# A change to a kernel

A Trainium2 kernel in raw Bass. Each change is traced through the code before it is run; then its result is given, and at the end why.

## The inputs

From the reference program:

~~~python
kernel_name = 'mk_decoder_postln_d1_seqx_r4_e786a2'
~~~

The reference program's inputs, by name, type and shape:

~~~text
x: float32 [16, 256, 256]
ctx_1024: float32 [16, 256, 256]
L0_attn_qkv_w: float32 [768, 256]
L0_attn_qkv_b: float32 [768]
L0_attn_proj_w: float32 [256, 256]
L0_attn_proj_b: float32 [256]
L0_xattn_Wq: float32 [256, 256]
L0_xattn_bq: float32 [256]
L0_xattn_Wk: float32 [256, 256]
L0_xattn_bk: float32 [256]
L0_xattn_Wv: float32 [256, 256]
L0_xattn_bv: float32 [256]
L0_ffn_gate_w: float32 [16, 256]
L0_ffn_w_gate_up: float32 [16, 256, 256]
L0_ffn_w_down: float32 [16, 128, 256]
L0_ffn_shared_w_gate: float32 [704, 256]
L0_ffn_shared_w_up: float32 [704, 256]
L0_ffn_shared_w_down: float32 [256, 704]
L0_ffn_shared_gate_w: float32 [1, 256]
~~~

## The kernel

This version passes the check below. Parts that the changes do not touch are left out, as marked.

~~~python
from contextlib import ExitStack
import numpy as np
import concourse.bass as bass
from concourse import mybir
P = 128
ALU = mybir.AluOpType
ACT = mybir.ActivationFunctionType
AX = mybir.AxisListType
F32 = mybir.dt.float32
F32R = mybir.dt.float32r
I32 = mybir.dt.int32
NB = 16
# ... lines 13 to 15 left out
HD = D // H
TT = N // P
KC = D // P
TILES = NB * TT
GH = 4
GROUPS = H // GH
HALF = H // 2
# ... lines 23 to 27 left out
E = 16
NR = E + 2
BLOCKS = 2 * NB * N // P + E - 1
CLEAR = -(-BLOCKS // NB)
LOG_P = P.bit_length() - 1
FF = 704
FC = -(-FF // P)
FF_PAD = FC * P
# ... lines 36 to 48 left out
class Pipeline:
    def __init__(self, first, loop0, loop1, last, users, count=NB):
        self.first, self.loop0, self.loop1, self.last, self.users, self.count = first, loop0, loop1, last, users, count
# ... lines 52 to 56 left out
        before = sum(0 <= i + u[2] < self.count for i in range(self.first, upto) for u in mine)
# ... lines 58 to 60 left out
    def steps(self, eng, body, shorter=0):
# ... lines 62 to 64 left out
        if loop1 > self.loop0:
            with eng.Fori(0, (loop1 - self.loop0) // 2) as j:
# ... lines 67 to 70 left out
def product(pe, out, lhs, rhs, chunks=KC):
    todo = [(c, l, r) for c in range(chunks) for l, r in ((0, 0), (1, 0), (0, 1))]
    for n, (c, l, r) in enumerate(todo):
        last = pe.matmul(out, lhs(l, c), rhs(r, c), start=(n == 0), stop=(n == len(todo) - 1))
# ... lines 75 to 77 left out
def self_attention(nc, a, heads_dram, stacks_dram, ident, expert_rows, w_sgu, w_sdn, low):
# ... lines 79 to 82 left out
    with ExitStack() as ctx:
        def sb(name, shape, dt=F32):
            return ctx.enter_context(nc.sbuf_tensor(name, [P] + shape, dt))
        def sem(name):
            return ctx.enter_context(nc.semaphore(name))
# ... lines 88 to 152 left out
        GU_PIECES, S_PIECES, S_FIRST = KC * 3, KC * 3 + FC // 2, 2
# ... lines 154 to 163 left out
        def spread(name, lo, hi):
            return a[name].rearrange("(o n) -> o n", o=1)[:, lo:hi].broadcast_to([P, hi - lo])
        block = ctx.enter_context(nc.Block())
        @block.sync
        def _(sp):
# ... lines 169 to 180 left out
            def parts_out(b, kind, parts, order, done):
                for slot, part in enumerate(order):
# ... lines 183 to 338 left out
        def _(act):
# ... lines 340 to 357 left out
            def step(i):
                p, s, t, x = i + 2, i, i - 1, i - 2
                if s.inside():
                    if s.n == 0:
                        act.wait_ge(rows_zero, 1)
                    act.dma_start(expert_rows.rearrange("(k p) d -> p k d", p=P)[:, s.n * CLEAR:(s.n + 1) * CLEAR, :],
                                  no_rows[:].unsqueeze(1).broadcast_to([P, CLEAR, D])).then_inc(rows_cleared, 16)
# ... lines 365 to 402 left out
        def _(dve):
            dve.wait_ge(weights_hi, KC + 1)
            for c in range(KC):
                hi = w_qkv[:, 0, c, 0:2 * D].bitcast(F32).rearrange("p (o d s) -> p o d s", d=HD, s=HALF)
                dve.tensor_tensor(w_qkv[:, 1, c, 0:2 * D].rearrange("p (o d s) -> p o d s", d=HD, s=HALF),
                                  by_dim(w_raw[:, c, 0:2 * D]), hi, ALU.subtract)
            dve.tensor_tensor(w_qkv[:, 1, :, 2 * D:3 * D], w_raw[:, :, 2 * D:3 * D], w_qkv[:, 0, :, 2 * D:3 * D].bitcast(F32),
                              ALU.subtract).then_inc(weights_lo, 1)
# ... lines 411 to 421 left out
            def table(v, tile):
                return v[:, tile].unsqueeze(2).broadcast_to([P, 2, KC, P])
            def rotate(out, src, tile):
                o, s, w, h = columns(out), columns(src), table(sin_e, tile), P // 2
                dve.tensor_tensor(o[:, :, :, 0:h], s[:, :, :, h:P], w[:, :, :, 0:h], ALU.mult)
                return dve.tensor_tensor(o[:, :, :, h:P], s[:, :, :, 0:h], w[:, :, :, h:P], ALU.mult)
            def times_cos(out, src, tile):
                return dve.tensor_tensor(columns(out), columns(src), table(cos_e, tile), ALU.mult)
            dve.wait_ge(tables_in, 5 * 16)
            for tile in range(TT):
                for wide, thin in ((cos_e, cos_t), (sin_e, sin_t)):
                    dve.tensor_copy(wide[:, tile].rearrange("p q (d s) -> p q d s", s=HALF),
                                    thin[:, tile].unsqueeze(3).broadcast_to([P, 2, HD, HALF])).then_inc(bias_step, 1)
# ... lines 435 to 437 left out
            for tile in range(TT):
# ... lines 439 to 441 left out
                dve.tensor_tensor(roped_b[:, tile], roped_b[:, tile], t2[:, 0], ALU.add).then_inc(bias_step, 1)
# ... lines 443 to 446 left out
            def lo_of(i, name, hl, hi_done, b):
                dve.wait_ge(hi_done, b.n + 1)
                bank = fetch(i, name)
                dve.tensor_tensor(hl[:, 1], bank.rearrange("p (c t) -> p c t", c=KC), hl[:, 0].bitcast(F32),
                                  ALU.subtract).then_inc(read[BANK[name]], 1)
# ... lines 452 to 457 left out
            def step(i):
                p, s, x = i + 2, i, i - 2
                for n in range(H):
                    if s.inside():
# ... lines 462 to 469 left out
                        dve.tensor_reduce(neg_m[c][:, :, row], ps_s[n % 2].rearrange("p (t k) -> p t k", t=TT),
                                          AX.X, ALU.max, negate=True).then_inc(max_done, 1)
# ... lines 472 to 475 left out
                    if n == 7 and p.inside():
# ... lines 477 to 479 left out
                        dve.tensor_tensor(v_aug[p.n % VS][:, :, :, 0:HD], bank.rearrange("p (t h d) -> p t h d", t=TT, d=HD),
                                          v_b.rearrange("p (h d) -> p h d", d=HD).unsqueeze(1).broadcast_to([P, TT, H, HD]),
                                          ALU.add).then_inc(read[BANK["V"]], 1)
# ... lines 483 to 488 left out
        def _(pool):
# ... lines 490 to 492 left out
            def step(i):
                p = i + 2
                if p.inside():
                    pool.wait_ge(x_hi, p.n + 1)
                    pool.tensor_tensor(x_hl[:, 1], xT[p.par][:], x_hl[:, 0].bitcast(F32), ALU.subtract).then_inc(x_lo, 1)
                    for tile in range(TT):
                        pool.wait_ge(read[BANK[f"QK{tile}"]], use(i, f"QK{tile}"))
                        pool.tensor_tensor(t1[:, tile], t1[:, tile], t2[:, tile], ALU.add).then_inc(rope_b, 1)
# ... lines 501 to 503 left out
                        pool.tensor_tensor(t1[:, tile], t1[:, tile], roped_b[:, tile], ALU.add).then_inc(roped, 1)
                j = i.n - S_FIRST - 1
                if 0 <= j < S_PIECES:
                    pool.wait_ge(s_hi, j + 1)
                    pool.tensor_tensor(shared_part(1, j), s_raw[j % 2][:], shared_part(0, j).bitcast(F32), ALU.subtract
                                       ).then_inc(s_lo, 1)
            pipe.steps(pool, step)
def cross_attention(nc, a, heads_dram, x2_all, x2T_hl, logits, ident):
# ... lines 512 to 515 left out
    with ExitStack() as ctx:
        def sb(name, shape, dt=F32):
            return ctx.enter_context(nc.sbuf_tensor(name, [P] + shape, dt))
        def sem(name):
            return ctx.enter_context(nc.semaphore(name))
# ... lines 521 to 542 left out
        mv = sb("mv", [2, TT, 2])
        var_e = sb("var_e", [2, TT])
        rstd = sb("rstd", [2, TT])
# ... lines 546 to 600 left out
        def spread(name):
            return a[name].rearrange("(o n) -> o n", o=1).broadcast_to([P, D])
        def one(ap, b, how):
# ... lines 604 to 606 left out
        def _(sp):
# ... lines 608 to 611 left out
            def load(b):
# ... lines 613 to 616 left out
                for t in range(TT):
                    sp.dma_start(heads[b.par][:, t], one(heads_in_dram, b, "o r d w -> r (o d) w")[t * P:(t + 1) * P, 0:HD + 1]
                                 ).then_inc(heads_in[b.par], 16)
                sp.dma_start(cT[b.par][:], cT_dram[:, :, bass.ds(b.n * N, N)]).then_inc(cT_in[b.par], 16)
                sp.dma_start(xr[b.par][:], one(x_dram, b, "o p t d -> p (o t) d")).then_inc(xr_in[b.par], 16)
# ... lines 622 to 709 left out
        def _(act):
# ... lines 711 to 722 left out
            def step(i):
# ... lines 724 to 731 left out
                if b.inside():
# ... lines 733 to 737 left out
                    for q in range(TT):
                        last = act.activation(p2[:, q, :], out[:, q * N:(q + 1) * N], ACT.Exp, bias=neg_m2[:, q:q + 1],
# ... lines 740 to 744 left out
                if s.inside():
# ... lines 746 to 749 left out
                    for e in range(KC):
                        last = act.activation(xk_f[:, e, :], out[:, e * N:(e + 1) * N], ACT.Identity, bias=xk_b[:, e:e + 1])
# ... lines 752 to 758 left out
                    for e in range(KC):
                        last = act.activation(xq_f[:, e, :], out[:, e * N:(e + 1) * N], ACT.Identity,
                                              bias=xq_b[:, e:e + 1], scale=float(D) ** -0.5)
# ... lines 762 to 769 left out
        def _(dve):
            dve.memset(minus_half[:], -0.5).then_inc(consts, 1)
            dve.wait_ge(tables_in, 4 * 16)
            dve.tensor_scalar(xq_b[:], xq_b[:], float(D) ** -0.5, None, ALU.mult).then_inc(consts, 1)
            for n, (_, dst, raw) in enumerate(staged):
                dve.wait_ge(weights_hi, n + 1)
                dve.tensor_tensor(dst[:, 1], raw, dst[:, 0].bitcast(F32), ALU.subtract).then_inc(weights_lo, 1)
# ... lines 777 to 779 left out
            def lo_of(i, name, hl, hi_done, b):
                dve.wait_ge(hi_done, b.n + 1)
                out = fetch(i, name)
                dve.tensor_tensor(hl[:, 1], out.rearrange("p (c t) -> p c t", c=KC), hl[:, 0].bitcast(F32),
                                  ALU.subtract).then_inc(read[bank[name]], 1)
            def norm_stats(which, v, b):
# ... lines 786 to 790 left out
                for q in range(TT):
                    last = dve.bn_aggr(mv[:, which, q, :], stats[:, which, q, :])
                last.then_inc(mv_done[which], 1)
            def norm_apply(which, v, b, done):
                dve.wait_ge(rstd_done[which], b.n + 1)
                dve.wait_ge(mv_done[which], b.n + 1)
                for q in range(TT):
                    dve.tensor_scalar(v[:, q, :], v[:, q, :], mv[:, which, q, 0:1], rstd[:, which, q:q + 1],
                                      ALU.subtract, ALU.mult).then_inc(done, 1)
            def heads_normed(b):
                dve.wait_ge(heads_in[b.par], 16 * TT * (b.turn + b.c // 2 + 1))
                dve.reciprocal(rec[:], heads[b.par][:, :, HD, :]).then_inc(rec_done, 1)
# ... lines 803 to 805 left out
                for t in range(TT):
                    last = dve.tensor_tensor(att[:, t].rearrange("p (d w) -> p d w", w=HD), heads[b.par][:, t, 0:HD, :],
                                             rec[:, t].unsqueeze(1).broadcast_to([P, HD, HD]), ALU.mult)
                last.then_inc(att_done, 1)
            def step(i):
# ... lines 811 to 815 left out
                if b.inside():
                    if b.least(1):
                        dve.wait_ge(read[bank["S2"]], use(i - 1, "S2"))
                    dve.tensor_reduce(neg_m2[:], fetch(i, "S2").rearrange("p (t k) -> p t k", t=TT), AX.X, ALU.max,
                                      negate=True).then_inc(max2_done, 1)
                if s.inside():
                    dve.wait_ge(xb_done, s.n + 1)
                    dve.tensor_tensor(x1[s.par][:], fetch(i, "PJ").rearrange("p (t d) -> p t d", t=TT), xb[:],
                                      ALU.add).then_inc(read[bank["PJ"]], 1)
                    dve.wait_ge(read[bank["PJ"]], use(i, "PJ"))
                    norm_stats(0, x1[s.par], s)
                if b.inside():
                    dve.wait_ge(read[bank["S2"]], use(i, "S2"))
                    dve.reciprocal(rec2[:], sum2[:]).then_inc(rec2_done, 1)
# ... lines 830 to 833 left out
                if b.inside():
# ... lines 835 to 838 left out
                    for q in range(TT):
                        last = dve.scalar_tensor_tensor(out=x2[:, q, :], in0=out[:, q * D:(q + 1) * D],
                                                        scalar=rec2[:, q:q + 1], in1=x1[b.par][:, q, :],
                                                        op0=ALU.mult, op1=ALU.add)
# ... lines 843 to 845 left out
                if s.inside():
                    lo_of(i, "X1T", x1_hl, x1_hi, s)
                    dve.tensor_tensor(xv[:], fetch(i, "XV").rearrange("p (t d) -> p t d", t=TT),
                                      xv_b[:].unsqueeze(1).broadcast_to([P, TT, D]), ALU.add).then_inc(read[bank["XV"]], 1)
# ... lines 850 to 856 left out
                if s.inside():
# ... lines 858 to 860 left out
                    dve.tensor_tensor(xq_hl[:, 1], xq_f[:], xq_hl[:, 0].bitcast(F32), ALU.subtract).then_inc(xq_lo, 1)
# ... lines 862 to 865 left out
        def _(pool):
            def norm_root(which, b):
# ... lines 868 to 871 left out
                pool.tensor_scalar(var_e[:, which], mv[:, which, :, 1], EPS, None, ALU.add).then_inc(var_done[which], 1)
                pool.wait_ge(var_done[which], b.n + 1)
                pool.tensor_tensor(rstd[:, which], var_e[:, which], minus_half[:], ALU.pow).then_inc(rstd_done[which], 1)
            def step(i):
                s, b = i, i - 1
                if s.inside():
                    pool.wait_ge(c_hi, s.n + 1)
                    pool.tensor_tensor(c_hl[:, 1], cT[s.par][:], c_hl[:, 0].bitcast(F32), ALU.subtract).then_inc(c_lo, 1)
# ... lines 880 to 882 left out
                    pool.tensor_tensor(xb[:], xr[s.par][:], pj_b[:].unsqueeze(1).broadcast_to([P, TT, D]), ALU.add).then_inc(xb_done, 1)
# ... lines 884 to 886 left out
                if s.inside():
                    pool.wait_ge(xk_hi, s.n + 1)
                    pool.tensor_tensor(xk_hl[:, 1], xk_f[:], xk_hl[:, 0].bitcast(F32), ALU.subtract).then_inc(xk_lo, 1)
            pool.wait_ge(tables_in, 4 * 16)
            pool.wait_ge(consts, 1)
            pipe.steps(pool, step)
def back_end(nc, a, logits, x2_all, x2T_hl, w_sgu, w_sdn, low, xs, ys, out, ident):
    GROUP = 512
# ... lines 895 to 905 stand in the diff
    PAIRS = TILES // 2
    with ExitStack() as ctx:
        def sb(name, shape, dt=F32):
            return ctx.enter_context(nc.sbuf_tensor(name, [P] + shape, dt))
        def sem(name):
            return ctx.enter_context(nc.semaphore(name))
        used = [0]
        def in_low(columns):
            used[0] += columns
            return low[:, used[0] - columns:used[0]]
        w_gu = sb("w_gu", [E, 2, KC, 2 * P], F32R)
        w_dn = sb("w_dn", [E, 2, D], F32R)
        pos = sb("pos", [2, TILES], I32)
        block_expert = sb("block_expert", [BLOCKS], I32)
        w_top = sb("w_top", [2, TILES])
        w_shared = in_low(TILES)
        tri = in_low(P)
        ones = in_low(P)
        falling = in_low(E)
        blocks = in_low(BLOCKS)
        top1 = in_low(TILES)
        top2 = in_low(TILES)
        first = in_low(TILES)
        count_i = sb("count_i", [E], I32)
        room = sb("room", [E])
        end = [sb(f"end{p}", [E]) for p in range(2)]
        ended = in_low(BLOCKS)
        gap = in_low(TILES)
        gap_exp = in_low(TILES)
        gate_exp = in_low(TILES)
        xg = [sb(f"xg{p}", [2, KC, GROUP], F32R) for p in range(2)]
        hid = [in_low(GROUP) for p in range(2)]
        hid_hl = [sb(f"hid_hl{p}", [2, GROUP], F32R) for p in range(2)]
        rows = [in_low(2 * D).rearrange("p (k d) -> p k d", k=2) for p in range(RING4)]
        stats = [in_low(6) for p in range(4)]
# ... lines 941 to 946 stand in the diff
        hit, rest, one1, one2, both, upto0, upto1, ranks = (
            on_down(n).rearrange("p (t e) -> p t e", e=E) for n in range(8))
        upto = [upto0, upto1]
        before = on_down(8, 3)[:, 0:BLOCKS * E].rearrange("p (b e) -> p b e", e=E)
        held = [on_down(HELD_AT + 2 * g, 2).rearrange("p (q d) -> p q d", d=D) for g in range(HELD)]
        moved = [w_gu[:, t // 2, t % 2].rearrange("p c n -> p (c n)").bitcast(F32).rearrange("p (k d) -> p k d", k=2)
                 for t in range(TILES)]
        xe = [row[:, 0, :] for row in rows]
# ... lines 955 to 961 left out
        ps_before = ps_gate[RANKS_AT % 2].rearrange("p (t e) -> p t e", e=E)
        ps_total = ps_up[RANKS_AT % 2].rearrange("p (t e) -> p t e", e=E)
# ... lines 964 to 967 left out
        routed = sem("routed")
        consts_set = sem("consts_set")
        gap_ready = sem("gap_ready")
        exps_done = sem("exps_done")
# ... lines 972 to 974 left out
        placed = sem("placed")
# ... lines 976 to 984 left out
        y_read = sem("y_read")
# ... lines 986 to 994 left out
        heT_full = sem("heT_full")
        heT_hi = sem("heT_hi")
        heT_lo = sem("heT_lo")
        ye_full = sem("ye_full")
        ye_done = sem("ye_done")
        added = sem("added")
        summed = sem("summed")
        stats_done = sem("f_stats_done")
# ... lines 1003 to 1008 stand in the diff
        xT_dram = x2T_hl.rearrange("q (c p) t -> p q c t", p=P)
        out_dram = out.rearrange("(t p) d -> p t d", p=P)
        xs_dram = xs.rearrange("(k p) d -> k p d", p=P)
        ys_dram = ys.rearrange("(k p) d -> k p d", p=P)
        gu_dram = a["w_gate_up"].rearrange("e (c p) n -> e p c n", p=P)
        dn_dram = a["w_down"].rearrange("e p n -> p e n")
        PIECES = E + E // 2
        def piece_source(n):
            return gu_dram[n] if n < E else dn_dram[:, 2 * (n - E):2 * (n - E) + 2, :]
        def piece(r, n):
            return w_gu[:, n, r] if n < E else w_dn[:, 2 * (n - E):2 * (n - E) + 2, r, :]
        def tile(t):
            return x2_all[:, t, :]
        def expert_steps(eng, body, ahead=0, before=None):
# ... lines 1023 to 1026 left out
                    before(turn, steps)
                for c in steps:
                    body(Step(turn, c, BY))
            run(0, range(start))
            with eng.Fori(0, turns) as j:
                run(j, range(start, start + BY))
            run(0, range(start + BY * turns, BLOCKS + 3 + ahead))
        SENT = 32 * TILES // RING4
        def sent(t):
# ... lines 1036 to 1041 stand in the diff
            return BY // RING4 * k.turn + k.c // RING4 + 1
        block = ctx.enter_context(nc.Block())
        @block.sync
        def _(sp):
            def load_group(g):
                if g >= 2:
                    sp.wait_ge(up_full, FC * (g - 1))
                for part in range(2):
                    sp.dma_start(xg[g % 2][:, part].bitcast(F32), xT_dram[:, part, :, g * GROUP:(g + 1) * GROUP]
                                 ).then_inc(xg_in[g % 2], 16)
            def load_raw(lo, hi):
                for n in range(lo, hi):
# ... lines 1054 to 1056 left out
            load_group(0)
            load_group(1)
            for dst, src in ((tri, a["tri"]), (falling, a["falling"]), (blocks, a["blocks"])):
                sp.dma_start(dst[:], src).then_inc(consts_in, 16)
            load_raw(0, 4)
            load_group(2)
            load_raw(4, 8)
            load_group(3)
            load_raw(8, 20)
# ... lines 1066 to 1072 stand in the diff
            def load_block(k):
                if k.least(RING4):
                    sp.wait_ge(xeT_full, k.n - RING4 + 1)
                sp.dma_start(xe[k.c % RING4][:], xs_dram[bass.ds(k.n, 1)].rearrange("o p d -> p (o d)")
                             ).then_inc(xe_in[k.c % RING4], 16)
            def step(k):
                if k.static and k.n == 0:
                    for b in range(RING4 - 1):
                        load_block(Step(0, b, BY))
                if there(k + 3):
                    load_block(k + 3)
                y = k - 4
                if there(y) and y.least(0):
                    sp.wait_ge(ye_done, y.n + 1)
# ... lines 1087 to 1092 stand in the diff
                sp.dma_start(out_dram[:, t, :], tile(t)).then_inc(out_done, 16)
            sp.wait_ge(out_done, 16 * TILES)
        @block.tensor
        def _(pe):
            def group(k):
                return 2 * k.turn + k.c // FC
            def hidden(k):
                f, buf = k.c % FC, k.c // FC % 2
                if f == 0:
                    pe.wait_ge(xg_in[buf], 32 * (k.turn + k.c // FC // 2 + 1))
                if k.least(2):
                    pe.wait_ge(silu_done, k.n - 1)
                if k.static and k.n == RANKS_AT:
# ... lines 1106 to 1112 left out
            def down(k):
                f = k.c % FC
                if f == 0 and k.least(FC):
                    pe.wait_ge(y_read, GT * group(k))
                pe.wait_ge(hid_lo, k.n + 1)
                for q in range(GT):
                    for n, (l, r) in enumerate(((0, 0), (1, 0), (0, 1))):
                        last = pe.matmul(ps_y[q][:, 0:D], hid_hl[k.c % 2][:, l, q * P:(q + 1) * P],
                                         w_sdn[:, r, f, :], start=(f == 0 and n == 0), stop=(f == FC - 1 and n == 2))
                if f == FC - 1:
                    last.then_inc(y_full, 1)
            def rank_counts():
# ... lines 1125 to 1127 left out
                pe.wait_ge(silu_done, RANKS_AT - 1)
                pe.wait_ge(hid_done, RANKS_AT - 1)
                pe.matmul(ps_before, tri[:], both, start=True, stop=True).then_inc(counted, 1)
                pe.matmul(ps_total, ones[:], both, start=True, stop=True).then_inc(counted, 1)
            def chunk(c, turn=0):
                k = Step(turn, c, 2 * FC)
                hidden(k)
                if k.least(1):
                    down(k - 1)
            for c in range(RANKS_AT):
                chunk(c)
# ... lines 1139 to 1148 stand in the diff
            pe.wait_ge(raw_lo, PIECES)
            expert = {}
            def load_experts(turn, steps):
                expert.clear()
                c0, c1 = max(steps[0] - 3, 0), min(steps[-1], BLOCKS)
                _, values = nc.values_load_multi_w_load_instructions(
                    block_expert[0:1, bass.ds(BY * turn + c0, c1 - c0)], engines=[mybir.EngineType.PE], min_val=0, max_val=E - 1,
                    skip_runtime_bounds_check_because="routing clamps the ids to 0 .. E - 1 on the chip")
# ... lines 1157 to 1190 left out
            hidden(Step(0, FIRST_LATE))
            for c in range(FIRST_LATE + 1, CHUNKS):
                chunk(c)
            down(Step(0, CHUNKS - 1))
        @block.scalar
        def _(act):
            def silu(c):
                act.wait_ge(gate_full, c + 1)
                if c >= 2:
                    act.wait_ge(hid_lo, c - 1)
                act.activation(hid[c % 2][:], ps_gate[c % 2][:, :], ACT.Silu).then_inc(silu_done, 1)
            def hi(c):
                act.wait_ge(hid_done, c + 1)
                if c >= 2:
                    act.wait_ge(up_full, c)
                act.copy(hid_hl[c % 2][:, 0], hid[c % 2][:]).then_inc(hid_hi, 1)
            def split(n):
                if n >= PIECES:
                    return
                act.wait_ge(raw_in[n % RING4], 16 * (n // RING4 + 1))
                if n == E:
                    act.wait_ge(placed, 1)
                    act.wait_ge(held_added, GT * HELD)
                act.copy(piece(0, n), rows[n % RING4][:]).then_inc(raw_hi, 1)
            def chunks(lo, hi_):
                for c in range(lo, hi_):
                    silu(c)
# ... lines 1218 to 1224 stand in the diff
                    if c >= SPLIT_AT:
                        split(2 * (c - SPLIT_AT) + 1)
            chunks(0, FIRST_LATE)
            def step(k):
                if there(k):
                    act.wait_ge(xeT_full, k.n + 1)
                    if k.least(2):
                        act.wait_ge(gu_full, k.n - 1)
# ... lines 1233 to 1235 left out
                    act.wait_ge(gu_full, b.n + 1)
                    if b.least(2):
                        act.wait_ge(heT_full, b.n - 1)
                    act.activation(he[b.c % 2][:], ps_gu[b.c % 2][:, 0:P], ACT.Silu).then_inc(he_silu, 1)
                b = k - 2
                if b.least(0) and there(b):
                    act.wait_ge(heT_full, b.n + 1)
                    if b.least(2):
# ... lines 1244 to 1250 stand in the diff
                return v[:].unsqueeze(2).broadcast_to([P, TILES, E])
            expert_logits = logits[:, :, 0:E]
            fall = falling[:].unsqueeze(1).broadcast_to([P, TILES, E])
            def best():
                dve.wait_ge(consts_in, 3 * 16)
                dve.tensor_reduce(top1[:], expert_logits, AX.X, ALU.max).then_inc(routed, 1)
                dve.wait_ge(routed, 1)
                dve.tensor_tensor(hit, expert_logits, each(top1), ALU.is_equal).then_inc(routed, 1)
                dve.wait_ge(routed, 2)
                dve.tensor_tensor(hit, hit, fall, ALU.mult).then_inc(routed, 1)
                dve.wait_ge(routed, 3)
                dve.tensor_reduce(first[:], hit, AX.X, ALU.max).then_inc(routed, 1)
                dve.wait_ge(routed, 4)
                dve.tensor_tensor(one1, fall, each(first), ALU.is_equal).then_inc(routed, 1)
            def second_best():
                dve.wait_ge(routed, 5)
                dve.scalar_tensor_tensor(out=rest, in0=one1, scalar=-3.0e38, in1=expert_logits, op0=ALU.mult,
                                         op1=ALU.add).then_inc(routed, 1)
                dve.wait_ge(routed, 6)
                dve.tensor_reduce(top2[:], rest, AX.X, ALU.max).then_inc(routed, 1)
                dve.wait_ge(routed, 7)
                dve.tensor_tensor(gap[:], top2[:], top1[:], ALU.subtract).then_inc(gap_ready, 1)
                dve.tensor_tensor(hit, rest, each(top2), ALU.is_equal).then_inc(routed, 1)
            def chosen():
                dve.wait_ge(routed, 8)
                dve.tensor_tensor(hit, hit, fall, ALU.mult).then_inc(routed, 1)
                dve.wait_ge(routed, 9)
                dve.tensor_reduce(first[:], hit, AX.X, ALU.max).then_inc(routed, 1)
                dve.wait_ge(routed, 10)
                dve.tensor_tensor(one2, fall, each(first), ALU.is_equal).then_inc(routed, 1)
                dve.wait_ge(routed, 11)
                dve.tensor_tensor(both, one1, one2, ALU.add).then_inc(both_ready, 1)
            def counts():
                dve.wait_ge(counted, 2)
# ... lines 1285 to 1310 stand in the diff
                dve.tensor_copy(count_i[:], at[:, TILES - 1]).then_inc(routed, 1)
                dve.wait_ge(routed, n + 2)
                dve.tensor_scalar(count_i[:], count_i[:], P - 1, None, ALU.add).then_inc(routed, 1)
                dve.wait_ge(routed, n + 3)
                dve.tensor_scalar(count_i[:], count_i[:], LOG_P, None, ALU.logical_shift_right).then_inc(routed, 1)
                dve.wait_ge(routed, n + 4)
# ... lines 1317 to 1323 stand in the diff
                    step, src, dst = 1 << n, end[n % 2], end[1 - n % 2]
                    dve.wait_ge(routed, ROOMS + n)
# ... lines 1326 to 1352 stand in the diff
            def hold(g):
                dve.wait_ge(y_full, g + 1)
                for q in range(GT):
                    dve.tensor_scalar(held[g][:, q, :], ps_y[q][:, 0:D], w_shared[:, GT * g + q:GT * g + q + 1], None,
                                      ALU.mult).then_inc(y_read, 1)
            def add_held(g):
                rows_sent(g)
                dve.wait_ge(y_read, GT * (g + 1))
                for q in range(GT):
                    t = GT * g + q
                    dve.tensor_tensor(tile(t), tile(t), held[g][:, q, :], ALU.add).then_inc(held_added, 1)
            def outputs(g):
                dve.wait_ge(y_full, g + 1)
                rows_sent(g)
                for q in range(GT):
                    t = GT * g + q
                    dve.scalar_tensor_tensor(out=tile(t), in0=ps_y[q][:, 0:D], scalar=w_shared[:, t:t + 1], in1=tile(t),
                                             op0=ALU.mult, op1=ALU.add).then_inc(y_read, 1)
            def lo(n):
                if n < PIECES:
                    dve.wait_ge(raw_hi, n + 1)
                    dve.tensor_tensor(piece(1, n), rows[n % RING4][:], piece(0, n).bitcast(F32), ALU.subtract).then_inc(raw_lo, 1)
            def gated(c):
                dve.wait_ge(silu_done, c + 1)
                dve.wait_ge(up_full, c + 1)
                dve.tensor_tensor(hid[c % 2][:], hid[c % 2][:], ps_up[c % 2][:, :], ALU.mult).then_inc(hid_done, 1)
# ... lines 1379 to 1384 stand in the diff
                    lo(2 * (c - SPLIT_AT))
# ... lines 1386 to 1419 stand in the diff
                if there(k):
                    dve.wait_ge(xeT_hi, k.n + 1)
                    dve.tensor_tensor(xeT_hl[k.c % 2][:, 1], ps_xeT[k.c % 2][:, 0:D].rearrange("p (c t) -> p c t", c=KC),
                                      xeT_hl[k.c % 2][:, 0].bitcast(F32), ALU.subtract).then_inc(xeT_lo, 1)
                b = k - 1
                if b.least(0) and there(b):
                    dve.wait_ge(he_silu, b.n + 1)
                    dve.tensor_tensor(he[b.c % 2][:], he[b.c % 2][:], ps_gu[b.c % 2][:, P:2 * P], ALU.mult).then_inc(he_done, 1)
                b = k - 2
                if b.least(0) and there(b):
                    dve.wait_ge(heT_hi, b.n + 1)
                    dve.tensor_tensor(heT_hl[b.c % 2][:, 1], ps_heT[b.c % 2][:, 0:P], heT_hl[b.c % 2][:, 0].bitcast(F32),
                                      ALU.subtract).then_inc(heT_lo, 1)
                b = k - 3
                if b.least(0) and there(b):
                    dve.wait_ge(ye_full, b.n + 1)
                    if b.least(RING4):
                        dve.wait_ge(ye_out[b.c % RING4], 16 * uses(b) - 16)
                    dve.tensor_copy(ye[b.c % RING4][:], ps_ye[b.c % 2][:, 0:D]).then_inc(ye_done, 1)
            expert_steps(dve, step)
            def combine(m):
                pair = (2 * m, 2 * m + 1)
                for t in pair:
                    dve.wait_ge(rows_moved[t % RING4], fetched(t))
                for k, done in ((0, added), (1, summed)):
                    for t in pair:
                        if k:
                            dve.wait_ge(added, t + 1)
                        dve.scalar_tensor_tensor(out=tile(t), in0=moved[t][:, k, :], scalar=w_top[:, k, t:t + 1], in1=tile(t),
                                                 op0=ALU.mult, op1=ALU.add).then_inc(done, 1)
                for t in pair:
                    dve.wait_ge(summed, t + 1)
                    apart(dve, met)
                    dve.bn_stats(stats[t % 4][:], tile(t)).then_inc(stats_done, 1)
                if m >= 2:
                    dve.wait_ge(rstd_done, m - 1)
                for t in pair:
# ... lines 1457 to 1486 stand in the diff
            pool.memset(minus_half[:], -0.5).then_inc(consts_set, 1)
            pool.wait_ge(consts_set, 2)
            pool.wait_ge(placed, 1)
            for t in range(TILES):
                if t >= RING4:
                    pool.wait_ge(rows_moved[t % RING4], sent(t - RING4))
                for k in range(2):
                    pool.indirect_dma_start(out=xs, out_offset=bass.IndirectOffsetOnAxis(ap=pos[:, k, t:t + 1], axis=0),
                                            in_=tile(t), in_offset=None).then_inc(rows_moved[t % RING4], 16)
            for p in range(RING4):
                pool.wait_ge(ye_out[p], 16 * ((BLOCKS - p + RING4 - 1) // RING4))
            def gather(m):
                for t in (2 * m, 2 * m + 1):
                    if t >= RING4:
                        pool.wait_ge(rows_moved[t % RING4], fetched(t - RING4))
                    for k in range(2):
                        pool.indirect_dma_start(out=moved[t][:, k, :], out_offset=None, in_=ys,
                                                in_offset=bass.IndirectOffsetOnAxis(ap=pos[:, k, t:t + 1], axis=0)
# ... lines 1505 to 1510 stand in the diff
                pool.tensor_tensor(rstd[m % 2][:], var_e[m % 2][:], minus_half[:], ALU.pow).then_inc(rstd_done, 1)
            for m in range(PAIRS):
                gather(m)
                if m >= 3:
                    root(m - 3)
            for m in range(PAIRS - 3, PAIRS):
                root(m)
def layer(nc, a, out):
# ... lines 1519 to 1525 left out
    with ExitStack() as ctx:
# ... lines 1527 to 1531 left out
        w_sdn = sb("w_sdn", [2, FC, D], F32R)
        self_attention(nc, a, heads, stacks, ident, xs, w_sgu, w_sdn, low)
        logits = sb("logits", [TILES, NR])
        x2_all = sb("x2_all", [TILES, D])
        cross_attention(nc, a, heads, x2_all, x2T_hl, logits, ident)
        back_end(nc, a, logits, x2_all, x2T_hl, w_sgu, w_sdn, low, xs, ys, out, ident)
def host_arrays(v):
    f = {k: np.ascontiguousarray(x) for k, x in v.items()}
    out = {
# ... lines 1541 to 1553 left out
        "routerT": np.ascontiguousarray(np.concatenate(
            [f["L0_ffn_gate_w"], f["L0_ffn_shared_gate_w"], np.zeros((P - E - 1, D), np.float32)]).T),
# ... lines 1556 to 1560 left out
    scale = np.array([HD ** -0.5, 1.0], np.float32)[None, :, None]
    out["cos"] = np.ascontiguousarray(np.cos(angle)[:, None, :] * scale)
    out["sin"] = np.ascontiguousarray((np.sin(angle) * sign)[:, None, :] * scale)
# ... lines 1564 to 1572 left out
    out["falling"] = np.tile(np.arange(E, 0, -1, dtype=np.float32), (P, 1))
# ... lines 1574 to 1585 left out
~~~

## The check

Each version is built for the chip and then run in the instruction-level simulator with its race detector on. The run must end, and the outputs must be finite and agree with the reference within bounds. A version can fail by a data race, a semaphore race, a deadlock, NaN or inf, wrong values, a read of memory that it has not written, or a refusal by the build. The simulator fills memory that was never written with NaN and refuses most reads of bytes that still belong to an earlier tile.

## Change 1, to the kernel above

~~~diff
--- before.py
+++ after.py
@@ -895,11 +895,12 @@
     GT = GROUP // P
     GROUPS_ALL = TILES // GT
     CHUNKS = FC * GROUPS_ALL
-    EARLY = 5
+    EARLY = 4
     HELD = 2
     FIRST_LATE = FC * EARLY
-    RANKS_AT = 4
-    SPLIT_AT = 10
+    RANKS_AT = 2
+    EXPS_AT = 2
+    SPLIT_AT = 8
     RING4 = 4
     BY = 16
     HELD_AT = 11
@@ -941,6 +942,7 @@
         mv = [in_low(4).rearrange("p (t v) -> p t v", t=2) for p in range(2)]
         var_e = [in_low(2) for p in range(2)]
         rstd = [in_low(2) for p in range(2)]
+        shift = [in_low(2) for p in range(2)]
         minus_half = sb("f_minus_half", [2])
         def on_down(at, count=1):
             return w_dn[:, at:at + count].rearrange("p e r n -> p (e r n)").bitcast(F32)
@@ -1003,6 +1005,7 @@
         mv_done = sem("f_mv_done")
         var_done = sem("f_var_done")
         rstd_done = sem("f_rstd_done")
+        shifted = sem("f_shifted")
         normed = sem("normed")
         out_done = sem("out_done")
         met = sem("h_met")
@@ -1036,6 +1039,8 @@
             return 32 * (t // RING4 + 1)
         def fetched(t):
             return SENT + sent(t)
+        def combined_at(c):
+            return max(0, min((4 * (c - FIRST_LATE) - 4) // 5, GT * (c // FC) // 2, PAIRS))
         def there(k):
             return not k.static or 0 <= k.n < BLOCKS
         def uses(k):
@@ -1066,7 +1071,6 @@
             load_group(4)
             load_raw(20, PIECES)
             load_group(5)
-            load_group(6)
             sp.wait_ge(raw_lo, PIECES)
             for p in range(RING4):
                 sp.wait_ge(rows_moved[p], SENT)
@@ -1087,6 +1091,7 @@
                     sp.dma_start(ys_dram[bass.ds(y.n, 1)].rearrange("o p d -> p (o d)"), ye[y.c % RING4][:]
                                  ).then_inc(ye_out[y.c % RING4], 16)
             expert_steps(sp, step, 1)
+            load_group(6)
             load_group(7)
             for t in range(TILES):
                 sp.wait_ge(normed, t + 1)
@@ -1139,10 +1144,8 @@
             rank_counts()
             down(Step(0, RANKS_AT - 1))
             hidden(Step(0, RANKS_AT))
-            chunk(RANKS_AT + 1)
-            with pe.Fori(0, EARLY // 2) as j:
-                for c in range(2 * FC):
-                    chunk(FC + c, j)
+            for c in range(RANKS_AT + 1, FIRST_LATE):
+                chunk(c)
             down(Step(0, FIRST_LATE - 1))
             pe.wait_ge(hid_done, FIRST_LATE)
             pe.wait_ge(y_read, GT * EARLY)
@@ -1218,7 +1221,7 @@
                     if c >= SPLIT_AT:
                         split(2 * (c - SPLIT_AT))
                     hi(c)
-                    if c == RANKS_AT - 2:
+                    if c == EXPS_AT:
                         act.wait_ge(gap_ready, 1)
                         act.activation(gap_exp[:], gap[:], ACT.Exp).then_inc(exps_done, 1)
                         act.activation(gate_exp[:], logits[:, :, E], ACT.Exp, scale=-1.0).then_inc(exps_done, 1)
@@ -1244,7 +1247,20 @@
                         act.wait_ge(ye_full, b.n - 1)
                     act.copy(heT_hl[b.c % 2][:, 0], ps_heT[b.c % 2][:, 0:P]).then_inc(heT_hi, 1)
             expert_steps(act, step)
-            chunks(FIRST_LATE, CHUNKS)
+            def norm(m):
+                act.wait_ge(shifted, m + 1)
+                for t in (2 * m, 2 * m + 1):
+                    act.activation(tile(t), tile(t), ACT.Identity, bias=shift[m % 2][:, t % 2:t % 2 + 1],
+                                   scale=rstd[m % 2][:, t % 2:t % 2 + 1]).then_inc(normed, 1)
+            m = 0
+            for c in range(FIRST_LATE, CHUNKS):
+                silu(c)
+                hi(c)
+                while m + 1 < combined_at(c):
+                    norm(m)
+                    m += 1
+            for m in range(m, PAIRS):
+                norm(m)
         @block.vector
         def _(dve):
             def each(v):
@@ -1285,26 +1301,18 @@
                 dve.tensor_copy(upto[0], ps_total).then_inc(counts_read, 1)
                 dve.wait_ge(counts_read, 1)
                 dve.tensor_tensor(ranks, ps_before, upto[0], ALU.subtract).then_inc(counts_read, 1)
-            def shares():
-                dve.wait_ge(exps_done, 2)
-                dve.tensor_scalar(top1[:], gap_exp[:], 1.0, None, ALU.add).then_inc(routed, 1)
-                dve.tensor_scalar(top2[:], gate_exp[:], 1.0, None, ALU.add).then_inc(routed, 1)
-                dve.wait_ge(routed, 13)
-                dve.reciprocal(w_top[:, 0], top1[:]).then_inc(routed, 1)
-                dve.reciprocal(w_shared[:], top2[:]).then_inc(routed, 1)
-                dve.wait_ge(routed, 15)
-                dve.tensor_tensor(w_top[:, 1], w_top[:, 0], gap_exp[:], ALU.mult).then_inc(routed, 1)
+            CHOSEN = 11
             STEPS = TILES.bit_length() - 1
             def over_tiles(lo, hi):
                 for n in range(lo, hi):
                     step, src, dst = 1 << n, upto[n % 2], upto[1 - n % 2]
                     if n:
-                        dve.wait_ge(routed, 16 + n)
+                        dve.wait_ge(routed, CHOSEN + n)
                     dve.tensor_copy(dst[:, 0:step], src[:, 0:step])
                     dve.tensor_tensor(dst[:, step:], src[:, step:], src[:, 0:TILES - step], ALU.add).then_inc(routed, 1)
             def rooms():
                 at = upto[STEPS % 2]
-                n = 16 + STEPS
+                n = CHOSEN + STEPS
                 dve.wait_ge(routed, n)
                 dve.wait_ge(counts_read, 2)
                 dve.tensor_tensor(ranks, ranks, at, ALU.add).then_inc(routed, 1)
@@ -1317,7 +1325,7 @@
                 dve.tensor_copy(room[:], count_i[:]).then_inc(routed, 1)
                 dve.wait_ge(routed, n + 5)
                 dve.tensor_copy(end[0][:], room[:]).then_inc(routed, 1)
-            ROOMS = 16 + STEPS + 6
+            ROOMS = CHOSEN + STEPS + 6
             E_STEPS = E.bit_length() - 1
             def ends():
                 for n in range(E_STEPS):
@@ -1326,27 +1334,42 @@
                     dve.tensor_copy(dst[:, 0:step], src[:, 0:step])
                     dve.tensor_tensor(dst[:, step:], src[:, step:], src[:, 0:E - step], ALU.add).then_inc(routed, 1)
             ENDS = ROOMS + E_STEPS
+            def places():
+                last = end[E_STEPS % 2]
+                dve.wait_ge(routed, ENDS)
+                dve.tensor_tensor(room[:], last[:], room[:], ALU.subtract).then_inc(routed, 1)
+                dve.wait_ge(routed, ENDS + 1)
+                dve.tensor_scalar(room[:], room[:], float(P), None, ALU.mult).then_inc(routed, 1)
+                dve.wait_ge(routed, ENDS + 2)
+                dve.tensor_tensor(ranks, ranks, room[:].unsqueeze(1).broadcast_to([P, TILES, E]), ALU.add).then_inc(routed, 1)
+                dve.wait_ge(routed, ENDS + 3)
+                for k, one in enumerate((one1, one2)):
+                    dve.tensor_tensor(one, one, ranks, ALU.mult).then_inc(routed, 1)
+                    dve.wait_ge(routed, ENDS + 4 + 2 * k)
+                    dve.tensor_reduce((top1, top2)[k][:], one, AX.X, ALU.add).then_inc(routed, 1)
+                    dve.wait_ge(routed, ENDS + 5 + 2 * k)
+                    last = dve.tensor_copy(pos[:, k], (top1, top2)[k][:])
+                last.then_inc(placed, 1)
+            PLACES = ENDS + 7
+            def shares():
+                dve.wait_ge(exps_done, 2)
+                dve.wait_ge(placed, 1)
+                dve.tensor_scalar(top1[:], gap_exp[:], 1.0, None, ALU.add).then_inc(routed, 1)
+                dve.tensor_scalar(top2[:], gate_exp[:], 1.0, None, ALU.add).then_inc(routed, 1)
+                dve.wait_ge(routed, PLACES + 2)
+                dve.reciprocal(w_top[:, 0], top1[:]).then_inc(routed, 1)
+                dve.reciprocal(w_shared[:], top2[:]).then_inc(routed, 1)
+                dve.wait_ge(routed, PLACES + 4)
+                dve.tensor_tensor(w_top[:, 1], w_top[:, 0], gap_exp[:], ALU.mult).then_inc(routed, 1)
+            SHARES = PLACES + 5
             def experts_of_blocks():
                 last = end[E_STEPS % 2]
-                dve.wait_ge(routed, ENDS)
                 dve.tensor_tensor(before, last[:].unsqueeze(1).broadcast_to([P, BLOCKS, E]),
                                   blocks[:].unsqueeze(2).broadcast_to([P, BLOCKS, E]), ALU.is_le).then_inc(routed, 1)
-                dve.tensor_tensor(room[:], last[:], room[:], ALU.subtract).then_inc(routed, 1)
-                dve.wait_ge(routed, ENDS + 2)
+                dve.wait_ge(routed, SHARES + 1)
                 dve.tensor_reduce(ended[:], before, AX.X, ALU.add).then_inc(routed, 1)
-                dve.tensor_scalar(room[:], room[:], float(P), None, ALU.mult).then_inc(routed, 1)
-                dve.wait_ge(routed, ENDS + 4)
+                dve.wait_ge(routed, SHARES + 2)
                 dve.tensor_scalar(block_expert[:], ended[:], float(E - 1), None, ALU.min).then_inc(routed, 1)
-            def places():
-                dve.tensor_tensor(ranks, ranks, room[:].unsqueeze(1).broadcast_to([P, TILES, E]), ALU.add).then_inc(routed, 1)
-                dve.wait_ge(routed, ENDS + 6)
-                for k, one in enumerate((one1, one2)):
-                    dve.tensor_tensor(one, one, ranks, ALU.mult).then_inc(routed, 1)
-                    dve.wait_ge(routed, ENDS + 7 + 2 * k)
-                    dve.tensor_reduce((top1, top2)[k][:], one, AX.X, ALU.add).then_inc(routed, 1)
-                    dve.wait_ge(routed, ENDS + 8 + 2 * k)
-                    last = dve.tensor_copy(pos[:, k], (top1, top2)[k][:])
-                last.then_inc(placed, 1)
             def rows_sent(g):
                 for t in range(GT * g, GT * (g + 1)):
                     dve.wait_ge(rows_moved[t % RING4], sent(t))
@@ -1379,6 +1402,9 @@
             def hidden_lo(c):
                 dve.wait_ge(hid_hi, c + 1)
                 dve.tensor_tensor(hid_hl[c % 2][:, 1], hid[c % 2][:], hid_hl[c % 2][:, 0].bitcast(F32), ALU.subtract).then_inc(hid_lo, 1)
+            best()
+            second_best()
+            chosen()
             for c in range(FIRST_LATE):
                 gated(c)
                 if c >= SPLIT_AT:
@@ -1386,34 +1412,27 @@
                 hidden_lo(c)
                 if c >= SPLIT_AT:
                     lo(2 * (c - SPLIT_AT) + 1)
-                if c == 0:
-                    best()
-                if c == 1:
-                    second_best()
-                if c == 2:
-                    chosen()
                 if c == RANKS_AT - 1:
                     counts()
+                if c == 2:
+                    over_tiles(0, STEPS)
+                if c == 3:
+                    rooms()
+                    ends()
                 if c == 4:
+                    places()
+                if c == 5:
                     shares()
-                    over_tiles(0, 2)
-                if c == 5:
-                    over_tiles(2, STEPS)
                 if c > 0 and c % FC == 0:
                     if c // FC - 1 < HELD:
                         hold(c // FC - 1)
                     else:
                         outputs(c // FC - 1)
-                if c == 6:
-                    rooms()
                 if c == 7:
-                    ends()
                     experts_of_blocks()
-                if c == 8:
-                    places()
-                if c == 14:
+                if c == 13:
                     add_held(0)
-                if c == 17:
+                if c == 15:
                     add_held(1)
             outputs(EARLY - 1)
             def step(k):
@@ -1457,30 +1476,31 @@
                     dve.wait_ge(stats_done, t + 1)
                     apart(dve, met)
                     dve.bn_aggr(mv[m % 2][:, t % 2, :], stats[t % 4][:]).then_inc(mv_done, 1)
-            def norm(m):
+            def shifts(m):
                 dve.wait_ge(mv_done, 2 * m + 2)
                 dve.wait_ge(rstd_done, m + 1)
-                for t in (2 * m, 2 * m + 1):
-                    dve.tensor_scalar(tile(t), tile(t), mv[m % 2][:, t % 2, 0:1], rstd[m % 2][:, t % 2:t % 2 + 1], ALU.subtract,
-                                      ALU.mult).then_inc(normed, 1)
+                if m >= 2:
+                    dve.wait_ge(normed, 2 * m - 2)
+                dve.scalar_tensor_tensor(out=shift[m % 2][:], in0=mv[m % 2][:, :, 0], scalar=-1.0, in1=rstd[m % 2][:],
+                                         op0=ALU.mult, op1=ALU.mult).then_inc(shifted, 1)
             m = 0
             for c in range(FIRST_LATE, CHUNKS):
                 gated(c)
                 hidden_lo(c)
                 if c > FIRST_LATE and c % FC == 0:
                     outputs(c // FC - 1)
-                if 4 * (c - FIRST_LATE) >= 5 * m + 8 and 2 * m + 2 <= GT * (c // FC):
+                while m < combined_at(c):
                     combine(m)
                     if m:
-                        norm(m - 1)
+                        shifts(m - 1)
                     m += 1
             outputs(GROUPS_ALL - 1)
             for n in range(GT):
                 dve.wait_ge(y_read, GT * GROUPS_ALL - GT + n + 1)
             for m in range(m, PAIRS):
                 combine(m)
-                norm(m - 1)
-            norm(PAIRS - 1)
+                shifts(m - 1)
+            shifts(PAIRS - 1)
         @block.gpsimd
         def _(pool):
             pool.memset(ones[:], 1.0).then_inc(consts_set, 1)
@@ -1505,6 +1525,8 @@
                                                 ).then_inc(rows_moved[t % RING4], 16)
             def root(m):
                 pool.wait_ge(mv_done, 2 * m + 2)
+                if m >= 2:
+                    pool.wait_ge(normed, 2 * m - 2)
                 apart(pool, met)
                 pool.tensor_scalar(var_e[m % 2][:], mv[m % 2][:, :, 1], EPS, None, ALU.add).then_inc(var_done, 1)
                 pool.wait_ge(var_done, m + 1)
~~~

### Trace

1. Hunks in order.
- Constants: EARLY 5→4 (FIRST_LATE 30→24), RANKS_AT 4→2, EXPS_AT=2 new, SPLIT_AT 10→8.
- New `shift` (two pairs of columns in `low`), new semaphore `shifted`, new `combined_at(c)`.
- SP: `load_group(6)` moves behind the expert steps.
- PE: the Fori over chunks becomes a static loop over 3..23.
- Act: exps at c == EXPS_AT; the norm of `tile(t)` moves here, interleaved with the late chunks.
- DVE routing: `shares` goes behind `places`; `routed` is renumbered; the slots per chunk change; `add_held` moves to 13 and 15.
- DVE tail: `norm` becomes `shifts`; combines are paced by `combined_at`.
- Pool: `root(m)` waits on `normed`.
Sizes: groups 0..7 are loaded, so GROUPS_ALL=8, TILES=32, PAIRS=16, FC=6, CHUNKS=48, STEPS=5, E_STEPS=4, PIECES=24.

2. Are the `routed` numbers right? `best` gives 1..5, `second_best` 6, 7, 8, `chosen` 9, 10, 11, so CHOSEN=11. `over_tiles` gives 12..16 and its trip n waits 11+n. `rooms` has n=16; its six increments end at 22=ROOMS. `ends` ends at 26=ENDS. `places`: 27, 28, 29, then 30 and 31, then 32 and 33, with waits 26, 27, 28, 29, 30, 31, 32, 33; PLACES=33. `shares`: 34, 35, wait 35; 36, 37, wait 37; 38=SHARES. `experts_of_blocks`: 39, 40, 41, with waits 39 and 40. All agree.

3. Do reused buffers survive? `shares` overwrites `top1` and `top2` after `dve.wait_ge(placed, 1)`, which follows both copies into `pos` on the in-order VectorE queue. `w_shared` is first read by `hold(0)` at c=6, written at c=5 and covered by the wait on 37. `before` is read at c=7, after `placed`; ScalarE overwrites that part of `w_dn` in `split(16)` only after `held_added` reaches 8, which `add_held(1)` supplies at c=15. That ordering holds.

4. Rank counts with RANKS_AT=2. The outputs are `ps_gate[0]` and `ps_up[0]`; the waits `silu_done` 1 and `hid_done` 1 cover the readers of chunk 0. `both` is made before the chunk loop. DVE runs `counts` at c=1 after `hidden_lo(1)`; PE issues the two matmuls before `down(1)`, so neither blocks the other. The wait in `hidden` at RANKS_AT is partly left out.

5. Could the loads deadlock? `split(8)` falls at c=12; its load stands behind `load_group(3)`, which needs `up_full` 12, reached in chunk 11. `split(20)` falls at c=18 behind `load_group(4)`, which needs 18, reached in chunk 17. `split(16)` at c=16 needs `add_held(1)` at DVE c=15, and that needs only rows sent after `placed` at c=4. `load_group(5)` needs 24, and chunk 23 gives it. `load_group(6)` needs 30, reachable only in the late chunks, and it now stands after the experts; chunk 36 is its first user. No cycle appears.

6. The static PE loop: `Step(0, c, 12)` for c up to 23 gives `group` = c//6 and the `xg_in` wait 32*(c//6//2+1), that is 64 for groups 2 and 3. After it PE waits `y_read` 16, given by `hold(0)`, `hold(1)`, `outputs(2)` and `outputs(3)`.

7. The norm handover. DVE at chunk c has issued `shifts(m)` up to `combined_at(c)`-2; Act runs `norm(m)` while m+1 < `combined_at(c)`, the same set. `shift[m % 2]` is rewritten after `normed` 2m-2, which is `norm(m-2)`; `root(m)` guards `rstd` by the same count. `norm(m-2)` runs at an earlier chunk than `shifts(m)`, and `root(2)` needs only `norm(0)`, so the loop of waits stays open. The ACTIVATE takes per-partition scale and bias as the Trainium skill allows. Act writes `tile(t)` after `bn_stats` through `shifted`, and SP stores after `normed`.

8. Now the pace of `combine`. With FIRST_LATE=24: c=27 gives 8//5=1, c=30 20//5=4, c=36 44//5=8, c=41 min(64//5=12, 12)=12, c=42 min(68//5=13, 4*7//2=14)=13, c=43 min(14, 14)=14. So `combine(12)` runs in chunk 42, on tiles 24 and 25. Who wrote those tiles last? In the same chunk, just before: `if c > FIRST_LATE and c % FC == 0: outputs(c // FC - 1)` is `outputs(6)`, which writes tiles 24..27 with `.then_inc(y_read, 1)`.

9. Does any wait order that write before the read? Between them `combine(12)` waits only `rows_moved[t % RING4]` at `fetched(t)` (gathers issued by Pool, independent of `outputs(6)`). Its first instruction has `in1=tile(t)` and `out=tile(t)` for t=24. No `y_read` wait stands there. After the loop the kernel does have it, for the last group: `dve.wait_ge(y_read, GT * GROUPS_ALL - GT + n + 1)`. The Trainium skill states that queue order on VectorE does not make a same-engine read-after-write safe and that it needs a semaphore.

10. Was that ordered before by another path? With the old bound 4*(c-30) >= 5m+8, pair 12 waited for c=47. By then PE had passed `pe.wait_ge(y_read, GT * group(k))` at `down(42)`, and later `up_full` counts taken in `gated` carried the ordering back. In the new c=42, `gated(42)` comes before `outputs(6)`, so no such return exists. Pair 13 at c=43 is similar: `hidden(43)` precedes `down(42)` on PE, so `up_full` 44 does not imply `y_read` 28.

11. Do other chunks share this? At c=30 `outputs(4)` writes tiles 16..19 while `combine(3)` uses 6 and 7; at c=36 tiles 20..23 are written and pair 7 is already done. Only group 6 is met too soon.

12. Weighing: counts, waits and reuse close elsewhere; the capacity of `low` for four more columns cannot be formed. The remaining fault is the unordered read and write of tiles 24 and 25 by `combine(12)` behind `outputs(6)`, present on every schedule as a missing ordering, even though three instructions may separate the two in time. The forecast is a data race report. The remaining doubt is whether the detector treats in-order instructions a few places apart on one engine as ordered.

Verdict before the run: it fails with a data race (chance of passing: 17 in 100).

### Result

The version failed with a data race.

~~~text
RaceCondition: Single-core race (core 0)
READ(x2_all) without proper synchronization with prior op WRITE(x2_all) which is DVE instruction #1503, but this READ is only synchronized with DVE instructions through #1501.
Prior Instruction I-12427 : DVE TensorScalarPtr wait:S[rows_moved3]>=224 out=[dt.float32@x2_all_set+6144:[[8192, 128], [1, 256]]] in=[dt.float32@ps_f4_set:[[512, 128], [1, 256]], dt.float32@low_set+24:[[4096, 128], [1, 1]], dt.float32@x2_all_set+6144:[[8192, 128], [1, 256]]] op0=AluOpType.mult reverse0=False op1=AluOpType.add reverse1=False apply_transpose=False is_tensor_scalar_addr=False is_scalar_tensor_tensor=True is_tensor_tensor_scan=False negate_second_output=False  update:S[y_read]++1
Current Instruction I-12433 : DVE TensorScalarPtr wait:S[rows_moved1]>=480 out=[dt.float32@x2_all_set+6144:[[8192, 128], [1, 256]]] in=[dt.float32@w_gu_set+12288:[[16384, 128], [1, 256]], dt.float32@w_top_set+24:[[64, 128], [1, 1]], dt.float32@x2_all_set+6144:[[8192, 128], [1, 256]]] op0=AluOpType.mult reverse0=False op1=AluOpType.add reverse1=False apply_transpose=False is_tensor_scalar_addr=False is_scalar_tensor_tensor=True is_tensor_tensor_scan=False negate_second_output=False  update:S[added]++1
~~~

## Trying a fix

Steps 8 to 10 already found this fault. Offset 6144 is tile 24 (6144/256): I-12427 is `outputs(6)` with update `y_read`, and I-12433 is `combine(12)` with update `added`. #1503 lies beyond the covered #1501. A repair needs a `y_read` wait of 28 between them, which also covers pair 13.

~~~diff
--- before.py
+++ after.py
@@ -1490,4 +1490,5 @@
                 if c > FIRST_LATE and c % FC == 0:
                     outputs(c // FC - 1)
+                    dve.wait_ge(y_read, GT * (c // FC))
                 while m < combined_at(c):
                     combine(m)
~~~

At c=42 the wait asks for 28, exactly the increments of `hold(0)`, `hold(1)` and `outputs(2)` to `outputs(6)`, so none is left uncounted and all are already issued; it cannot block. `add_held` uses the same form. Tiles 24 to 27 are then settled before pairs 12 and 13. Chunks 30 and 36 get counts 20 and 24. The tail keeps its own waits. The remaining risk is a second fault in chunks 43 to 47 or the last norms. Chance of passing: 88 in 100.

The patched version passed the check.

The run confirms that the added wait removes the reported race; the patched version was not run on a chip. It cures the fault with more order than needed. The try's "needs a `y_read` wait of 28" is false: 26 covers tiles 24 and 25, and pair 13 was already ordered through `hidden_lo(43)`. The counts 20 and 24 at chunks 30 and 36 close no race. The try's "it cannot block" holds for deadlock only: the wait does hold the queue until the counted writes finish.

## Why change 1 failed

The deciding rule, from the message and the Trainium skill's vector page, is that queue order alone does not order a same-engine write and read. Before the change pair 12 waited until chunk 47. By then waits through other engines had carried the order back, such as `hid_hi` in `hidden_lo(43)`, which follows `gated(43)` behind `outputs(6)`.

On a chip (not run), the vector page measures one intervening DVE op as enough to remove the stale read, and at least two stand between here, so likely only the checker objects.

The trace in hindsight. The forecast before the run was right. Steps 8 and 9 decided it, with the pacing arithmetic and the missing `y_read` wait; step 10 holds for pair 12.

Step 3 is false in naming `split(16)` as the overwrite of `before`: `before` is `on_down(8, 3)`, experts 8 to 10, and `piece` puts `split(16)` on experts 0 and 1, so `split(20)` and `split(21)` overwrite it. They come later on the same ScalarE queue, so the ordering still holds.

Step 5 is false in "needs only rows sent after `placed`": `add_held(1)` also has `dve.wait_ge(y_read, GT * (g + 1))`, 8, met by `hold(1)` at chunk 12, so no deadlock follows. Step 7's "runs at an earlier chunk" fails for `shifts(15)`: it and `norm(13)` both run after the last chunk. `norm(13)` waits only for `shifts(13)`, which stands ahead of `shifts(15)` on the queue, so the loop of waits still stays open. Step 9 is false in "it needs a semaphore": the page lists one intervening DVE op as another remedy. Step 10 is false in "Pair 13 at c=43 is similar": `hidden_lo(43)` waits `hid_hi` 44, which follows `hid_done` 44 from `gated(43)`, a DVE instruction behind `outputs(6)`. By the message's count of DVE instructions "through" a number, pair 13 was therefore ordered, and only pair 12 was exposed.

Step 4 left `hidden` at `RANKS_AT` open on left-out lines. The results settle step 12's doubts: the version was built and ran, the checker does flag DVE instructions a few places apart, and the patched version passed with the rest of the change in place.

To carry over. When a change brings a same-engine write and a later read closer together, recheck whether a wait or an explicit drain between them still orders them, the wait being on the increment of the writer or of a later compute instruction of its queue, directly or through another engine that waited for one of them. Check the trip where the two come closest.
